# A change to a kernel

A Trainium2 kernel in raw Bass. Each change is traced through the code before it is run; then its result is given, and at the end why.

## The inputs

From the reference program:

~~~python
kernel_name = 'mk_macaron_d1_jaxref_r8_e076c8'
~~~

The reference program's inputs, by name, type and shape:

~~~text
L0_attn_hidden_states: float32 [8, 256, 256]
L0_attn_Wq: float32 [256, 192]
L0_attn_Wk: float32 [256, 192]
L0_attn_Wv: float32 [256, 384]
L0_attn_Wa: float32 [256, 6]
L0_attn_Wb: float32 [256, 6]
L0_attn_Wg: float32 [256, 384]
L0_attn_Wo: float32 [384, 256]
L0_attn_conv_wq: float32 [192, 4]
L0_attn_conv_wk: float32 [192, 4]
L0_attn_conv_wv: float32 [384, 4]
L0_attn_A_log: float32 [6]
L0_attn_dt_bias: float32 [6]
L0_attn_norm_weight: float32 [64]
L0_ffn_gate_w: float32 [8, 256]
L0_ffn_w1: float32 [8, 256, 176]
L0_ffn_w2: float32 [8, 176, 256]
L0_ffn_w3: float32 [8, 256, 176]
L0_ffn_sw1: float32 [256, 176]
L0_ffn_sw2: float32 [176, 256]
L0_ffn_sw3: float32 [256, 176]
~~~

## The kernel

This version passes the check below. Parts that the changes do not touch are left out, as marked.

~~~python
from contextlib import ExitStack
import itertools
import concourse.bass as bass
from concourse import mybir
ALU = mybir.AluOpType
ACT = mybir.ActivationFunctionType
AX_X = mybir.AxisListType.X
F32 = mybir.dt.float32
F32R = mybir.dt.float32r
BF16 = mybir.dt.bfloat16
I32 = mybir.dt.int32
P = 128
B, T, D = 8, 256, 256
CH = 32
NQ = P // CH
NG = B // NQ
NC = T // CH
NT = NG * NC
# ... lines 19 to 28 left out
H, DK, DV = 6, 32, 64
QK, VD = H * DK, H * DV
FEAT = 2 * QK + VD
FM = FEAT // P
GAB = VD + 2 * H
KO = VD // P
INST = NT * H
IH = INST // 32
SENT = (6, 3, 3)
assert sum(SENT) * 8 == INST
TAPS = 4
PAD = TAPS - 1
# ... lines 41 to 46 stand in the diff
MAXT = GTOK // P
TOP = 2
XR, YR, GR = 4, 4, 8
XS = 3
ZW = GX * D // 4
SH = [("sh", n) for n in range(NT)]
EX = [("ex", x) for x in range(NX)]
FRONT = (12, 6)
JOBS = [SH[:FRONT[f]] + EX + SH[FRONT[f]:] for f in range(2)]
NJ = NX + NT
TURNED = [[q for q in range(NJ) if f == 1 or JOBS[f][q][0] == "ex"] for f in range(2)]
EXJ = [[q for q in range(NJ) if JOBS[f][q][0] == "ex"] for f in range(2)]
# ... lines 59 to 64 left out
LN2 = 3
# ... lines 66 to 68 left out
BACK = [(m, h) for h in range(NG) for m in range(FM)]
# ... lines 70 to 75 left out
def convolved(m, h):
    return FM * h + m + 1
def back(m, h, r):
    return 2 * BACK.index((m, h)) + r + 1
def normal_bank(ph, m):
    return 2 + 4 * (m // 4) + m % 2 if ph == 1 else m % 4
def of_kind(f, kind, q):
    return sum(k == kind for k, _ in JOBS[f][:q + 1])
def turned(f, q):
    return len(TURNED[0]) * f + TURNED[f].index(q)
def used(total, ring, r):
    return (total - r + ring - 1) // ring
def shared_at(n):
# ... lines 89 to 96 stand in the diff
C_UPTO = C_LT + P
C_FULL = C_UPTO + E * E
C_SLOT = C_FULL + MAXT
C_ALL = C_SLOT + GX + 1
def constants(np):
    c = np.zeros((P, C_ALL), np.float32)
    p = np.arange(P)
    same = p[:, None] // CH == p[None, :] // CH
    c[:, C_ID:C_ID + P] = np.eye(P)
    c[:, C_TRI:C_TRI + P] = same & (p[:, None] <= p[None, :])
    c[:, C_STR:C_STR + P] = same & (p[:, None] > p[None, :])
# ... lines 108 to 114 stand in the diff
    c[:, C_ONE:C_ONE + E] = e + 0.5 - (E - 1)
    c[:, C_LT:C_LT + P] = p[:, None] < p[None, :]
    c[:, C_UPTO:C_UPTO + E * E] = (e[None, :] <= e[:, None]).reshape(1, E * E)
    c[:, C_FULL:C_FULL + MAXT] = P * np.arange(MAXT) + 0.5
    c[:, C_SLOT:C_SLOT + GX + 1] = np.arange(GX + 1) + 0.5
    return c
def macaron(nc, x, wq, wk, wv, wg, wa, wb, wo, cwq, cwk, cwv, a_log, dt_bias, nw, gate_w,
            w1, w2, w3, sw1, sw2, sw3, consts, out):
    ctx = ExitStack()
    base = (nc.sbuf_base + 63) // 64 * 64
    room = nc.sbuf_usable_end - base
    def at(name, off, shape, dt=F32):
# ... lines 127 to 133 left out
    KB = 1024
# ... lines 135 to 138 left out
    ident = at("ident", o, [P, C_ALL])
# ... lines 140 to 152 left out
    cw = at("cw", o, [P, FM, TAPS])
    o += 4 * FM * TAPS
    alog, dtb = at("alog", o, [P, H]), at("dtb", o + 32, [P, H])
    o += 64
    nwt = at("nwt", o, [P, 1])
    o += 32
    gr = at("gr", o, [P, KD, E])
    gh = at("gh", o + 4 * KD * E, [P, KD, E], F32R)
    gl = at("gl", o + 8 * KD * E, [P, KD, E], F32R)
    o += 12 * KD * E
    XN = (o + 63) // 64 * 64
    xn = at("xn", XN, [P, NT, D])
    F = XN + 4 * NT * D
    FA = XN + 4 * 4 * D
    triu = ident[:, C_TRI:C_TRI + P]
# ... lines 168 to 174 stand in the diff
    W2B = 4 * NE * D
    def weights(f, up, down):
        t = {"w13h": [], "w13l": [], "w2h": [], "w2l": []}
        for i, (name, k) in enumerate(itertools.product(("w13h", "w13l"), range(KD))):
            t[name].append(at(f"{name}{k}_{f}", up[i], [P, NE, UP], F32R))
        for i, (name, k) in enumerate(itertools.product(("w2h", "w2l"), range(2))):
            t[name].append(at(f"{name}{k}_{f}", down[i], [HH, NE, D], F32R))
        return t
    RINGS = (("xin", [P, XR, D], F32), ("xh", [P, XS, KD, P], F32R), ("xl", [P, XS, KD, P], F32R),
             ("sil", [P, 2, HID], F32), ("a", [P, 2, HID], F32), ("ah", [HH, 2, 2, P], F32R), ("al", [HH, 2, 2, P], F32R),
             ("ysb", [P, YR, D], F32), ("rows", [P, GR, D], F32))
    PICKED = (("sc", [P, NG, NC, E], F32), ("rank", [P, NG, NC, E], F32), ("less", [P, NG, NC, E], F32),
# ... lines 187 to 226 left out
    qkv = at("qkv", o, [P, NT, FEAT])
# ... lines 228 to 231 left out
    BR = o
# ... lines 233 to 245 left out
    SL = 4 * INST * CH
    assert 12 * KD * FEAT >= SL and 2 * SL <= 8 * KD * (FEAT + GAB) + 4 * B * (PAD + T)
    dec = at("dec", BR, [P, INST, CH])
    kT = at("kT", BR + SL, [P, NT, QK])
    qgT = at("qgT", BR + 2 * SL, [P, NT, QK])
    kb = at("kb", YS, [P, NT // 2, QK])
# ... lines 252 to 263 left out
    ss_qk = at("ss_qk", o, [P, NT, 2 * H])
# ... lines 265 to 271 left out
    ge = at("ge", o, [P, 3, INST])
    o += 12 * INST
    TL = o
# ... lines 275 to 283 left out
    rhsd = at("rhsd", TL, [P, INST, CH])
    ltn = at("ltn", TL, [P, INST, CH])
    sq = at("sq", TL + 4 * TOK, [P, NT // 2, P])
    ysums = [ysum0, at("ysum1", TL, [P, NT * NQ, CH])] * (FM // 2)
    ysums[FM - 1] = at("ysum5", 40 * KB, [P, NT * NQ, CH])
    o = TL + 5 * SB
    assert o >= TL + SL
    kq = at("kq", 16 * KB, [P, 2, NT, QK])
    X = at("X", 16 * KB, [P, IH, CH, CH])
    U = at("U", 16 * KB + SL, [P, IH, CH, CH])
    S = at("S", 42 * KB, [P, 2, NG, VD])
# ... lines 295 to 308 left out
    t1["yg"] = [t1["rows"][:, i, :] for i in range(GR)]
    edge = at("edge", TL + SL, [P, FM, B, PAD])
    ffn = (t0, t1)
    kept = {name: [nc.dram_tensor(f"kept_{name}{k}", [HH if name[1] == "2" else P, NE, D if name[1] == "2" else UP],
                                  F32, kind="Internal").ap() for k in range(2)]
            for name in ("w13h", "w13l", "w2h", "w2l")}
    ps = ctx.enter_context(nc.psum_tensor("ps", [P, 8, 512], F32))
    sorted_x = [nc.dram_tensor(f"sorted_x{g}", [GX * P, D], F32, kind="Internal").ap() for g in range(NG)]
    sorted_y = [nc.dram_tensor(f"sorted_y{g}", [GX * P, D], F32, kind="Internal").ap() for g in range(NG)]
    tri_out = nc.dram_tensor("tri_out", [NQ, INST, CH, CH], F32, kind="Internal").ap()
    inv_in = nc.dram_tensor("inv_in", [NQ, INST, CH, CH], F32, kind="Internal").ap()
    names = (
        "x_in0 x_in1 const_in rw_sh rw_sd rw_p0 rw_p1 rw_p2 rw_p3 rw_2 rgate rattn small_in x_out0 x_out1 tri_w tri_r inv_w tt_in0 tt_in1 "
        "init_ok zero_ok zeroed0 zeroed1 whi_sh whi_p whi_2 wlo_sh wlo_p wlo_v kept_ok back13 back2 wgt_hi wgt_lo attn_hi attn_lo wo_sc "
        "st_ok ln_var ln_sd offset_ok xn_even xn_odd tr_ok xhi_ok xlo_ok "
# ... lines 324 to 331 stand in the diff
        "ost_ok osd_ok on_ok ot_ok oh_ok ol_ok wo_ok wo_ev").split()
    s = {n: sem(n) for n in names + [f"xin{r}" for r in range(XR)] + [f"yst{r}" for r in range(YR)]
         + [f"yg{r}" for r in range(GR)]}
    def acc3(pe, dst, lh, ll, rh, rl, start, stop, **kw):
        pe.matmul(dst, ll, rh, start=start, stop=False, **kw)
        pe.matmul(dst, lh, rl, start=False, stop=False, **kw)
        return pe.matmul(dst, lh, rh, start=False, stop=stop, **kw)
    def load_x(eng, g, r):
        for q in range(NQ):
            eng.dma_start(xres[CH * q:CH * q + CH, g * NC + r:(g + 1) * NC:NG, :],
                          x[r * NQ + q, g * T // 2:(g + 1) * T // 2].rearrange("(c t) d -> t c d", t=CH)
                          ).then_inc(s[f"x_in{g}"], 16)
    def send_triangles(eng, first):
        done = 0
        for groups in SENT:
            n = slice(done * 8, (done + groups) * 8)
            done += groups
            eng.wait_ge(s["gm_ev"], done)
            for q in (first, first + 1):
                eng.dma_start(tri_out[q, n].rearrange("n s t -> s n t"),
                              ltn[CH * q:CH * q + CH, n, :]).then_inc(s["tri_w"], 16)
# ... lines 353 to 362 left out
    def _(sp):
        def load_up(e0, e1, sm):
            for k in range(KD):
                r = slice(k * P, (k + 1) * P)
                for w, sw, c in ((w1, sw1, slice(0, HID)), (w3, sw3, slice(HID, UP))):
# ... lines 368 to 379 left out
        def bring_back():
# ... lines 381 to 383 left out
            def fetch_down(name, k, c):
                es = slice(c // 2 * 3, c // 2 * 3 + 3)
# ... lines 386 to 412 left out
        def clear_sorted(g):
            sp.wait_ge(s["zero_ok"], 1)
            rows = sorted_x[g].rearrange("(p r) d -> p (r d)", p=P)
            for i in range(GX * D // ZW):
                sp.dma_start(rows[:, i * ZW:(i + 1) * ZW], zero[:, :]).then_inc(s[f"zeroed{g}"], 16)
# ... lines 418 to 449 left out
        for k in range(KD):
            r = slice(k * P, (k + 1) * P)
            sp.dma_start(wqkv_r[:, k, 0:QK], wq[r, :]).then_inc(s["rattn"], 16)
            sp.dma_start(wqkv_r[:, k, QK:2 * QK], wk[r, :]).then_inc(s["rattn"], 16)
            sp.dma_start(wqkv_r[:, k, 2 * QK:FEAT], wv[r, :]).then_inc(s["rattn"], 16)
# ... lines 455 to 459 left out
        for w, rows in ((cwq, QK), (cwk, QK), (cwv, VD)):
            done = 0
            while done < rows:
                m, p0 = divmod(row, P)
                n = min(P - p0, rows - done)
# ... lines 465 to 493 left out
    def _(pe):
# ... lines 495 to 501 left out
        def turn_pair(ph, m):
# ... lines 503 to 506 left out
            for n in (2 * m, 2 * m + 1):
                pe.wait_ge(s[("xn_even", "xn_odd")[n % 2]], NP * ph + m + 1)
                place = n % 4 if ph == 1 else n
                for k in range(KD):
                    mm = pe.transpose(ps[:, normal_bank(ph, m), k * 2 * P + (n % 2) * P:k * 2 * P + (n % 2) * P + P],
                                      xn[:, place, k * P:(k + 1) * P], ident[:, C_ID:C_ID + P])
                mm.then_inc(s["tr_ok"], 1)
        def scores(f, g):
# ... lines 515 to 517 left out
            for i in range(2):
                tok = slice((2 * g + i) * CHUNK, (2 * g + i + 1) * CHUNK)
# ... lines 520 to 523 left out
        def turn_scores(f, g):
            pe.wait_ge(s["sig_ok"], NG * f + g + 1)
            for n in range(NC):
                mm = pe.transpose(ps[:, 4 + 2 * g, n * E:(n + 1) * E], ffn[f]["scT"][0:E, g, n * P:(n + 1) * P],
                                  ident[0:E, C_ID:C_ID + E])
            mm.then_inc(s["scT_ok"], 1)
        def positions(f, g):
# ... lines 531 to 538 left out
            for n in range(NC):
                later = NC - n
                mm = pe.matmul(ps[:, bank, c0 + (n + 1) * E:c0 + (NC + 1) * E].rearrange("p (n e) -> p n e", e=E),
                               t["ones_b"][:, :], chosen[:, g, n:n + 1, :].broadcast_to((P, later, E)),
                               start=False, stop=(n == NC - 1), skip_group_check=True)
            mm.then_inc(s["pos_ok"], 1)
        def feed_forward(f):
            t = ffn[f]
            expert = {}
            def turn_in(q):
                kind, i = JOBS[f][q]
                x_ = turned(f, q)
                if kind == "ex":
                    pe.wait_ge(s[f"xin{i % XR}"], 16 * (used(NX, XR, i % XR) * f + i // XR + 1))
                    rows = t["xin"][:, i % XR, :]
                else:
                    rows = xn2[:, i, :]
# ... lines 556 to 560 left out
                for k in range(KD):
                    mm = pe.transpose(ps[:, 2 + x_ % 2, k * P:(k + 1) * P], rows[:, k * P:(k + 1) * P],
                                      ident[:, C_ID:C_ID + P])
# ... lines 564 to 591 left out
            def turn_hidden(q):
# ... lines 593 to 595 left out
                for k in range(2):
                    mm = pe.transpose(ps[0:HH, 4 + q % 2, k * P:(k + 1) * P], t["a"][:, q % 2, k * HH:(k + 1) * HH],
                                      ident[:, C_ID:C_ID + P])
# ... lines 599 to 646 left out
        def project():
# ... lines 648 to 656 left out
            def features(m, h):
                for ch in (2 * h, 2 * h + 1):
                    n = bank()
                    c = slice(ch * CHUNK, (ch + 1) * CHUNK)
                    f = slice(m * P, (m + 1) * P)
# ... lines 662 to 665 left out
            def gate_tiles(r):
                for i in (2 * r, 2 * r + 1):
                    n = bank()
                    c = slice(i * P, (i + 1) * P)
# ... lines 670 to 673 left out
            def turn(m, h):
                pe.wait_ge(s["conv_ok"], convolved(m, h))
                for r in range(2):
                    if m > 0:
                        pe.wait_ge(s["tq_ev"], back(m - 1, h, r))
                    for i in range(4):
                        n = 8 * h + 4 * r + i
                        mm = pe.transpose(ps[:, 4 + 2 * h + r, i * P:(i + 1) * P],
                                          y[:, n * NQ:(n + 1) * NQ, :].rearrange("p b t -> p (b t)"),
                                          ident[:, C_ID:C_ID + P])
# ... lines 684 to 713 left out
            gate_tiles(7)
            turn(2, 1)
            features(5, 1)
            turn(3, 1)
            decays()
            turn(FM - 2, 1)
            grams(turn)
        def decays():
            pe.wait_ge(s["pj_ev"], FM * NCHUNK + NT)
            pe.wait_ge(s["g_ok"], 1)
            gall = small["g"][:, :, :].rearrange("p n h -> p (n h)")
# ... lines 725 to 738 stand in the diff
            pe.wait_ge(s["ge_ok"], 1)
            for i in range(INST):
                n, h = divmod(i, H)
                bank = (i // 8) % 4
                if i % (INST // 2) == 0:
                    pe.wait_ge(s["kT_ok"], 1 + i // (INST // 2))
                    pe.wait_ge(s["qT_ok"], 1 + i // (INST // 2))
                    pe.wait_ge(s["qk_ok"], 1 + i // (INST // 2))
                if i % 8 == 0 and i >= 4 * 8:
                    pe.wait_ge(s["gm_ev"], i // 8 - 3)
                f = slice(h * DK, (h + 1) * DK)
                for q in range(NQ):
                    r = slice(CH * q, CH * q + CH)
                    mm = pe.matmul(ps[r, bank, (i % 8) * 2 * CH:(i % 8 + 1) * 2 * CH], kT[r, n, f], kq[r, :, n, f],
                                   start=True, stop=True)
                if i % 8 == 7:
                    mm.then_inc(s["gm_ok"], 1)
            turn(FM - 1, 1)
        def chunk_steps():
            pe.wait_ge(s["gm_ev"], INST // 8)
            pe.wait_ge(s["tq_ev"], 4 * FM)
            pe.wait_ge(s["scaled_ok"], 1)
            pe.wait_ge(s["kE_ok"], 1)
            pe.wait_ge(s["vb_ok"], 1)
            pe.wait_ge(s["wo_sc"], 3)
            def each_pair(g):
                for h in range(H):
                    for r in range(0, P, PAIR):
                        yield g * H + h, slice(r, r + PAIR), slice(h * DV, (h + 1) * DV)
# ... lines 768 to 781 left out
            def turn(c):
                pe.wait_ge(s["on_ok"], c + 1)
                for g in range(NG):
                    if c > 0:
                        pe.wait_ge(s["wo_ev"], NG * (c - 1) + g + 1)
                    for k in range(KO):
                        mm = pe.transpose(ps[:, 6 + g, k * P:(k + 1) * P],
                                          qkv[:, c * NG + g, 2 * QK + k * P:2 * QK + (k + 1) * P],
                                          ident[:, C_ID:C_ID + P])
                    mm.then_inc(s["ot_ok"], 1)
            def deltas(c, g):
                pe.wait_ge(s["R_ok"], NG * c + g + 1)
                if c > LN2:
                    pe.wait_ge(s["l2_sc"], c - LN2)
# ... lines 796 to 806 left out
                pe.wait_ge(s["dlt_ok"], NG * c + g + 1)
                pe.wait_ge(s["kE_set"], c + 1)
                for i, r, v in each_pair(g):
                    mm = pe.matmul(ps[r, g, v], kEp[r, i, :], dlt[r, g, v], start=True, stop=True)
                mm.then_inc(s["su_ok"], 1)
            def project_out(c):
                for g in range(NG):
                    pe.wait_ge(s["ol_ok"], NG * c + g + 1)
                    for k in range(KO):
                        mm = acc3(pe, ps[:, 6 + g, 0:D], oh[:, g, k, :], ol[:, g, k, :],
                                  woh[:, k, :], wol[:, k, :], k == 0, k == KO - 1)
# ... lines 818 to 824 stand in the diff
                        mm = pe.transpose(ps[:, 2, (k * NG + g) * P:(k * NG + g + 1) * P],
                                          xn2[:, c * NG + g, k * P:(k + 1) * P], ident[:, C_ID:C_ID + P])
                mm.then_inc(s["l2_t"], 1)
            def scores(c):
                pe.wait_ge(s["l2_lo"], c + 1)
                if c > 0:
                    pe.wait_ge(s["l2_sc"], c)
                for k in range(KD):
                    mm = acc3(pe, ps[0:E, 3, 0:NG * P], gh[:, k, :], gl[:, k, :], xhi2[:, k, :], xlo2[:, k, :],
                              k == 0, k == KD - 1)
                mm.then_inc(s["l2_s"], 1)
            def turn_scores(c):
                pe.wait_ge(s["l2_sT"], c + 1)
                for g in range(NG):
                    mm = pe.transpose(ps[:, 3, g * E:(g + 1) * E], sT2[0:E, g * P:(g + 1) * P],
                                      ident[0:E, C_ID:C_ID + E])
                mm.then_inc(s["l2_st"], 1)
            for c in range(NC + LN2 + 1):
# ... lines 843 to 849 left out
                if c > LN2:
                    turn_scores(c - LN2 - 1)
# ... lines 852 to 859 left out
                if LN2 <= c < NC + LN2:
                    turn_rows(c - LN2)
# ... lines 862 to 867 left out
                if LN2 <= c < NC + LN2:
                    scores(c - LN2)
# ... lines 870 to 883 left out
    def _(act):
        def deviation_of(ph, g):
            act.wait_ge(s["ln_var"], NG * ph + g + 1)
            cs = slice(g * NC, (g + 1) * NC)
# ... lines 888 to 925 left out
        def high_pair(p):
            act.wait_ge(s[f"rw_p{p}"], 16 * 4)
            es = slice(2 * p, 2 * p + 2)
# ... lines 929 to 934 left out
        def keep(i):
# ... lines 936 to 940 left out
            es = slice(i // 4, i // 4 + 1) if i < 4 * NE else slice((i - 4 * NE) // 4 * 3, (i - 4 * NE) // 4 * 3 + 3)
# ... lines 942 to 1014 left out
        def convolve():
# ... lines 1016 to 1019 left out
            def silu_turned(m, h):
                for r in range(2):
                    n = 8 * h + 4 * r
                    act.wait_ge(s["tq_ok"], back(m, h, r))
                    act.activation(qkv[:, n:n + 4, m * P:(m + 1) * P],
# ... lines 1025 to 1027 left out
            half = [slice(h * NT * NQ // 2, (h + 1) * NT * NQ // 2) for h in range(NG)]
            def features(m, h):
# ... lines 1030 to 1045 left out
                act.activation(ysums[m][:, half[h], :], cb[:, m % 2, half[h], PAD:], ACT.Copy,
                               scale=cw[:, m, PAD:PAD + 1]).then_inc(s["tap_ok"], 1)
# ... lines 1048 to 1054 left out
            def squares(m, h):
                act.wait_ge(s["tq_ev"], back(m, h, 1))
                if 3 * h + m > 0:
                    act.wait_ge(s["l2_ss"], 3 * h + m)
                act.activation(sq[:, :, :], qkv[:, h * NT // 2:(h + 1) * NT // 2, m * P:(m + 1) * P],
                               ACT.Square).then_inc(s["sq_ok"], 1)
            def decay_and_beta():
                act.wait_ge(s["z_ok"], 1)
                act.activation(small["ez"][:, :, :], small["az"][:, :, :], ACT.Exp, scale=-1.0).then_inc(s["ez_ok"], 1)
                act.activation(small["eb"][:, :, :], ab[:, :, H:2 * H], ACT.Exp, scale=-1.0).then_inc(s["ez_ok"], 1)
                act.activation(alog[:, :], alog[:, :], ACT.Exp).then_inc(s["ez_ok"], 1)
                act.wait_ge(s["w_ok"], 1)
                act.activation(small["lnw"][:, :, :], small["w"][:, :, :], ACT.Ln).then_inc(s["lnw_ok"], 1)
                act.wait_ge(s["l2_ss"], 6)
                act.activation(ss_qk[:, :, 0:H], ss_qk[:, :, 0:H], ACT.Sqrt, scale=float(DK)).then_inc(s["l2_sd"], 1)
                act.activation(ss_qk[:, :, H:2 * H], ss_qk[:, :, H:2 * H], ACT.Sqrt).then_inc(s["l2_sd"], 1)
# ... lines 1071 to 1109 left out
            act.wait_ge(s["cum_ok"], 1)
            act.activation(ge[:, :, :].rearrange("p r i -> p (r i)"), ps[:, 0, 0:3 * INST],
                           ACT.Exp).then_inc(s["ge_ok"], 1)
            per = 512 // CH
            for r in range(INST // per):
                act.wait_ge(s["cum_ok"], r + 2)
                act.activation(dec[:, r * per:(r + 1) * per, :].rearrange("p i t -> p (i t)"), ps[:, (1 + r) % 4, :],
                               ACT.Exp).then_inc(s["dec_ok"], 1)
            silu_turned(FM - 2, 1)
            send_triangles(act, 2)
            silu_turned(FM - 1, 1)
            act.wait_ge(s["tq_ev"], 4 * FM)
            act.wait_ge(s["beta_ok"], 1)
            for n in range(NT):
                for h in range(H):
                    vv = qkv[:, n, 2 * QK + h * DV:2 * QK + (h + 1) * DV]
# ... lines 1126 to 1131 left out
        def chunk_steps():
            flat = "p n h -> p (n h)"
            def outputs(c):
                act.wait_ge(s["o_ok"], c + 1)
                act.wait_ge(s["R_ok"], NG * (c + 1))
                for g in range(NG):
                    e = act.copy(qkv[:, c * NG + g, 2 * QK:FEAT], ps[:, 4 + g, 0:VD])
# ... lines 1139 to 1155 left out
            def set_decayed(c):
                if c > 0:
                    act.wait_ge(s["o_ok"], c)
                on_diagonals(decp, dec[:, c * PER:(c + 1) * PER, :]).then_inc(s["dec_set"], 1)
# ... lines 1160 to 1163 left out
            def deviation(c):
                cs = slice(c * NG * H, (c + 1) * NG * H)
                act.wait_ge(s["ost_ok"], c + 1)
                act.activation(small["ostd"][:, :, :].rearrange(flat)[:, cs],
                               small["orms"][:, :, :].rearrange(flat)[:, cs], ACT.Sqrt).then_inc(s["osd_ok"], 1)
            def rows(c):
                act.wait_ge(s["l2_off"], c + 1)
                for n in range(c * NG, (c + 1) * NG):
                    act.activation(xn2[:, n, :], xres[:, n, :], ACT.Identity, bias=offset[:, n:n + 1],
                                   scale=rstd[:, n:n + 1]).then_inc(s["l2_xn"], 1)
# ... lines 1174 to 1178 left out
                act.copy(sT2[0:E, :], ps[0:E, 3, 0:NG * P]).then_inc(s["l2_sT"], 1)
            def row_deviation(c):
                act.wait_ge(s["l2_var"], c + 1)
                ns = slice(c * NG, (c + 1) * NG)
                act.activation(stdev[:, ns], vareps[:, ns], ACT.Sqrt).then_inc(s["l2_dev"], 1)
            act.wait_ge(s["sides_ok"], 1)
            act.wait_ge(s["scaled_ok"], 1)
            act.wait_ge(s["gm_ev"], INST // 8)
            set_grown(1)
            set_decayed(0)
            for c in range(NC + LN2 + 1):
                if 0 < c <= NC:
# ... lines 1191 to 1206 stand in the diff
                if c == NC - 1:
                    sigmoid2(0)
                if 2 <= c < NC + 2:
                    row_deviation(c - 2)
            sigmoid2(1)
        for g in range(NG):
            load_x(act, g, 1)
            if g == 0:
                act.dma_start(ident[:, :], consts[:, :]).then_inc(s["const_in"], 16)
        act.wait_ge(s["rgate"], 32)
        act.copy(gh[:, :, :], gr[:, :, :]).then_inc(s["wgt_hi"], 1)
# ... lines 1218 to 1234 left out
    def _(pool):
        def constants_for_positions(f):
# ... lines 1237 to 1239 left out
            pool.tensor_copy(t["before_b"][:, :], ident[:, C_LT:C_LT + P]).then_inc(s["init_ok"], 1)
# ... lines 1241 to 1248 left out
        def low_pair(p):
            t = ffn[0]
            pool.wait_ge(s["whi_p"], p + 1)
            es = slice(2 * p, 2 * p + 2)
# ... lines 1253 to 1256 left out
        def dispatch(f, g):
# ... lines 1258 to 1263 left out
            rows = (xn, xn2)[f]
            for n in range(NC):
                for k in range(TOP):
                    pool.indirect_dma_start(
                        sorted_x[g][:, :], bass.IndirectOffsetOnAxis(ap=ffn[f]["posi"][:, g, n * TOP + k:n * TOP + k + 1], axis=0),
                        rows[:, g * NC + n, :], None).then_inc(s[f"disp{g}"], 16)
# ... lines 1270 to 1282 left out
        def attention():
            first, last = NT * NQ // 2, NT * NQ
            def halo(m):
                pool.wait_ge(s["pj_ev"], evictions("F", m, 1))
                pool.wait_ge(s["edge_ok"], m + 1)
                if m >= 2:
                    pool.wait_ge(s["conv_ok"], convolved(m - 2, 1))
                pool.tensor_copy(cb[:, m % 2, first:first + B, 0:PAD], edge[:, m, :, :])
                pool.tensor_copy(cb[:, m % 2, first + B:last, 0:PAD],
                                 cb[:, m % 2, first:last - B, CH:CH + PAD]).then_inc(s["halo_ok"], 1)
            for m in range(FM - 1):
                halo(m)
            pool.wait_ge(s["g_ok"], 1)
            pool.wait_ge(s["conv_ok"], convolved(3, 1))
            pool.wait_ge(s["l2_ss"], 6)
            gall = small["g"][:, :, :].rearrange("p n h -> p (n h)")
# ... lines 1299 to 1321 stand in the diff
            kv = qkv[:, :, QK:2 * QK].rearrange("p n (h d) -> p n h d", h=H)
            pool.tensor_tensor(kv, kv, ge[:, 1, :].rearrange("p (n h) -> p n h", h=H).unsqueeze(3).broadcast_to(
                (P, NT, H, DK)), ALU.mult).then_inc(s["kE_ok"], 1)
            pool.wait_ge(s["gm_ok"], INST // 8)
            pool.memset(U[:, :, :, :], 0.0).then_inc(s["u_init"], 1)
            pool.wait_ge(s["u_init"], 1)
            pool.memset(U[:, :, :, :].rearrange("p h s t -> p h (s t)")[:, :, 0:CH * CH:CH + 1],
                        1.0).then_inc(s["u_init"], 1)
        def zero_pairs():
            pool.wait_ge(s["tq_ok"], 4 * FM)
            pool.memset(ttp[:, :, :, :], 0.0)
# ... lines 1333 to 1342 left out
        def set_scaled(c):
            for q in range(NQ):
                blocks_of = kEp[CH * q:CH * q + CH, :, q % 2 * CH:q % 2 * CH + CH]
                e = pool.tensor_copy(
                    blocks_of.rearrange("p (g h) d -> p g h d", g=NG),
                    qkv[CH * q:CH * q + CH, c * NG:(c + 1) * NG, QK:2 * QK].rearrange("p g (h d) -> p g h d", h=H))
# ... lines 1349 to 1360 left out
        def first_rows():
# ... lines 1362 to 1364 left out
            for c in range(CH - 1):
                rows, cols = min(c + 1, POOL_ROWS), CH - 1 - c
                tmp = tmpP[:, :, 0:rows * cols].rearrange("p h (j i) -> p h j i", j=rows)
                pool.tensor_tensor(tmp, X[:, :, c:c + 1, c + 1:CH].broadcast_to((P, IH, rows, cols)),
                                   U[:, :, 0:rows, c:c + 1].broadcast_to((P, IH, rows, cols)),
                                   ALU.mult).then_inc(s["row_ok"], 1)
                done += 1
                pool.wait_ge(s["row_ok"], done)
                dst = U[:, :, 0:rows, c + 1:CH]
# ... lines 1374 to 1400 left out
        pool.wait_ge(s["kE_ok"], 1)
# ... lines 1402 to 1413 left out
    def _(v):
        chain = [0]
        def link(ins):
            chain[0] += 1
            ins.then_inc(s["dch"], 1)
            v.wait_ge(s["dch"], chain[0])
        def layernorm_stats(ph, g):
            cs = slice(g * NC, (g + 1) * NC)
# ... lines 1422 to 1432 left out
        def normals(ph, g):
            cs = slice(g * NC, (g + 1) * NC)
            v.wait_ge(s["ln_sd"], NG * ph + g + 1)
            link(v.reciprocal(rstd[:, cs], stdev[:, cs]))
            v.scalar_tensor_tensor(out=offset[:, cs], in0=moments[:, cs, 0], scalar=-1.0, in1=rstd[:, cs],
                                   op0=ALU.mult, op1=ALU.mult).then_inc(s["offset_ok"], 1)
# ... lines 1439 to 1444 left out
        def normal(ph, n):
            if ph == 1 and n >= 4:
                v.wait_ge(s["tr_ok"], NT * ph + n - 3)
            v.tensor_scalar(xn[:, n % 4 if ph == 1 else n, :], xres[:, n, :], moments[:, n, 0:1], rstd[:, n:n + 1],
                            ALU.subtract, ALU.mult).then_inc(s["xn_even"], 1)
# ... lines 1450 to 1453 left out
        def low_part(ph, m):
# ... lines 1455 to 1457 left out
            c = slice(m * 2 * P, (m + 1) * 2 * P)
# ... lines 1459 to 1463 left out
        def low_pair(p):
            t = ffn[0]
            v.wait_ge(s["whi_p"], p + 1)
            es = slice(2 * p, 2 * p + 2)
# ... lines 1468 to 1479 left out
        def rank_experts(f, g):
# ... lines 1481 to 1484 left out
            pick = ident[:, C_TWO:C_TWO + E].unsqueeze(1).broadcast_to((P, NC, E))
            v.wait_ge(s["sig_ok"], NG * f + g + 1)
            link(v.tensor_tensor(gt, sc.unsqueeze(2).broadcast_to((P, NC, E, E)),
                                 sc.unsqueeze(3).broadcast_to((P, NC, E, E)), ALU.is_ge))
            link(v.tensor_tensor(gt.rearrange(flat), gt.rearrange(flat), tie.unsqueeze(1).broadcast_to((P, NC, E * E)),
                                 ALU.mult))
# ... lines 1491 to 1495 left out
        def weigh_experts(f, g):
            t = ffn[f]
            sc, rank, m01, mt = (t[n][:, g] for n in ("sc", "rank", "m01", "mt"))
            pick = ident[:, C_TWO:C_TWO + E].unsqueeze(1).broadcast_to((P, NC, E))
            pick1 = ident[:, C_ONE:C_ONE + E].unsqueeze(1).broadcast_to((P, NC, E))
# ... lines 1501 to 1503 left out
            link(v.tensor_tensor(mt, m01, sc.unsqueeze(2).broadcast_to((P, NC, TOP, E)), ALU.mult))
# ... lines 1505 to 1508 left out
            link(v.scalar_tensor_tensor(out=t["c01"][:, g], in0=t["s01"][:, g], scalar=2.5 * 0.5,
                                        in1=t["rden"][:, g].unsqueeze(2).broadcast_to((P, NC, TOP)),
                                        op0=ALU.mult, op1=ALU.mult))
        def place_rows(f, g):
# ... lines 1513 to 1516 left out
            rows = ps[:, bank, c0:c0 + NC * E].rearrange("p (n e) -> p n e", e=E)
            total = ps[:, bank, c0 + NC * E:c0 + (NC + 1) * E]
            link(v.tensor_tensor(t["full"][:, g], total.unsqueeze(2).broadcast_to((P, E, MAXT)),
                                 ident[:, C_FULL:C_FULL + MAXT].unsqueeze(1).broadcast_to((P, E, MAXT)), ALU.is_gt))
            link(v.tensor_reduce(t["tiles"][:, g], t["full"][:, g], AX_X, ALU.add))
            link(v.tensor_tensor(t["run"][:, g], upto, t["tiles"][:, g].unsqueeze(1).broadcast_to((P, E, E)), ALU.mult))
            link(v.tensor_reduce(t["ends"][:, g], t["run"][:, g], AX_X, ALU.add))
            link(v.tensor_tensor(t["starts"][:, g], t["ends"][:, g], t["tiles"][:, g], ALU.subtract))
            link(v.scalar_tensor_tensor(out=t["posb"][:, g], in0=t["starts"][:, g].unsqueeze(1).broadcast_to((P, NC, E)),
                                        scalar=float(P), in1=rows, op0=ALU.mult, op1=ALU.add))
            link(v.tensor_tensor(mt, m01, t["posb"][:, g].unsqueeze(2).broadcast_to((P, NC, TOP, E)), ALU.mult))
            link(v.tensor_reduce(t["s01"][:, g], mt, AX_X, ALU.add))
            v.tensor_copy(t["posi"][:, g, :], t["s01"][:, g].rearrange("p n k -> p (n k)")).then_inc(s["posi_ok"], 1)
            link(v.tensor_tensor(t["own"][:, :, :], ident[:, C_SLOT:C_SLOT + GX].unsqueeze(2).broadcast_to((P, GX, E)),
                                 t["ends"][:, g].unsqueeze(1).broadcast_to((P, GX, E)), ALU.is_gt))
# ... lines 1532 to 1537 left out
        def feed_forward(f):
            t = ffn[f]
            def product(q):
# ... lines 1541 to 1543 left out
                v.tensor_tensor(t["a"][:, q % 2, :], t["sil"][:, q % 2, :], ps[:, q % 2, HID:UP],
                                ALU.mult).then_inc(s["a_ok"], 1)
# ... lines 1546 to 1556 left out
            def add_shared(q):
# ... lines 1558 to 1561 left out
                v.scalar_tensor_tensor(out=xres[:, n, :], in0=ps[:, 6 + q % 2, 0:D], scalar=0.5, in1=xres[:, n, :],
                                       op0=ALU.mult, op1=ALU.add).then_inc(s["sh_ok"], 1)
            def combine(n):
                g, c = divmod(n, NC)
                v.wait_ge(s["sh_ok"], shared_at(n) if f == 0 else NT + (FRONT[1] if FRONT[1] <= n < NC else n + 1))
                for k in range(TOP):
                    slot = (n * TOP + k) % GR
                    v.wait_ge(s[f"yg{slot}"], 16 * (used(NT * TOP, GR, slot) * f + n * TOP // GR + 1))
                    ins = v.scalar_tensor_tensor(out=xres[:, n, :], in0=t["yg"][slot][:, :], scalar=t["c01"][:, g, c, k:k + 1],
                                                 in1=xres[:, n, :], op0=ALU.mult, op1=ALU.add)
# ... lines 1572 to 1620 left out
        def convolve(combine):
            m_ = small
            blocks_of = [slice(h * NT * NQ // 2, (h + 1) * NT * NQ // 2) for h in range(NG)]
            def tap(m, h, i):
                link(v.scalar_tensor_tensor(out=ysums[m][:, blocks_of[h], :], in0=cb[:, m % 2, blocks_of[h], i:i + CH],
                                            scalar=cw[:, m, i:i + 1], in1=ysums[m][:, blocks_of[h], :],
                                            op0=ALU.mult, op1=ALU.add))
            def taps(m, h):
                v.wait_ge(s["tap_ok"], convolved(m, h))
                if h == 1:
                    v.wait_ge(s["halo_ok"], m + 1)
                for i in range(1, PAD):
                    tap(m, h, i)
            def last_tap(m, h):
                if m > 0:
                    v.wait_ge(s["tq_ok"], back(m - 1, h, 1))
                v.scalar_tensor_tensor(out=y[:, blocks_of[h], :], in0=cb[:, m % 2, blocks_of[h], 0:CH], scalar=cw[:, m, 0:1],
                                       in1=ysums[m][:, blocks_of[h], :], op0=ALU.mult, op1=ALU.add).then_inc(s["conv_ok"], 1)
            def square_sums(m, h):
                per = P // DK
                v.wait_ge(s["sq_ok"], 3 * h + m + 1)
                v.tensor_reduce(ss_qk[:, h * NT // 2:(h + 1) * NT // 2, m * per:(m + 1) * per],
                                sq[:, :, :].rearrange("p n (h d) -> p n h d", d=DK), AX_X,
                                ALU.add).then_inc(s["l2_ss"], 1)
            def softplus_in():
                v.wait_ge(s["pj_ev"], evictions("G", 7))
                v.tensor_tensor(m_["z"][:, :, :], ab[:, :, 0:H], dtb[:, :].unsqueeze(1).broadcast_to((P, NT, H)),
# ... lines 1648 to 1650 left out
                v.scalar_tensor_tensor(out=m_["az"][:, :, :], in0=m_["z"][:, :, :], scalar=-1.0,
                                       in1=m_["z"][:, :, :], op0=ALU.mult, op1=ALU.max).then_inc(s["z_ok"], 1)
            def softplus_mid():
                v.wait_ge(s["ez_ok"], 3)
                link(v.tensor_scalar(m_["w"][:, :, :], m_["ez"][:, :, :], 1.0, None, ALU.add))
                v.tensor_scalar(m_["isone"][:, :, :], m_["w"][:, :, :], 1.0, None, ALU.is_equal).then_inc(s["w_ok"], 1)
                link(v.tensor_scalar(m_["eb"][:, :, :], m_["eb"][:, :, :], 1.0, None, ALU.add))
                v.reciprocal(m_["beta"][:, :, :], m_["eb"][:, :, :]).then_inc(s["beta_ok"], 1)
            def decay():
                v.wait_ge(s["lnw_ok"], 1)
                v.wait_ge(s["w_ok"], 1)
# ... lines 1662 to 1665 left out
                link(v.tensor_tensor(m_["lnw"][:, :, :], m_["lnw"][:, :, :], m_["ez"][:, :, :], ALU.mult))
                link(v.tensor_tensor(m_["lnw"][:, :, :], m_["lnw"][:, :, :], m_["w"][:, :, :], ALU.mult))
                link(v.scalar_tensor_tensor(out=m_["sp"][:, :, :], in0=m_["z"][:, :, :], scalar=0.0,
                                            in1=m_["lnw"][:, :, :], op0=ALU.max, op1=ALU.add))
                v.scalar_tensor_tensor(out=m_["g"][:, :, :], in0=m_["sp"][:, :, :], scalar=-1.0,
                                       in1=alog[:, :].unsqueeze(1).broadcast_to((P, NT, H)),
                                       op0=ALU.mult, op1=ALU.mult).then_inc(s["g_ok"], 1)
            taps(0, 0)
            last_tap(0, 0)
# ... lines 1675 to 1677 left out
            last_tap(1, 0)
# ... lines 1679 to 1681 left out
            last_tap(2, 0)
# ... lines 1683 to 1687 left out
            last_tap(3, 0)
# ... lines 1689 to 1694 left out
            last_tap(4, 0)
            taps(5, 0)
            square_sums(2, 0)
            last_tap(5, 0)
            taps(0, 1)
            last_tap(0, 1)
            taps(1, 1)
            last_tap(1, 1)
            taps(2, 1)
            last_tap(2, 1)
            square_sums(0, 1)
            taps(3, 1)
            last_tap(3, 1)
            square_sums(1, 1)
            softplus_in()
            square_sums(2, 1)
            softplus_mid()
            taps(4, 1)
            decay()
            last_tap(4, 1)
            v.wait_ge(s["l2_sd"], 2)
            v.reciprocal(ss_qk[:, :, :], ss_qk[:, :, :]).then_inc(s["unit_ok"], 1)
            v.wait_ge(s["unit_ok"], 1)
# ... lines 1718 to 1754 stand in the diff
            q4 = qkv[:, :, 0:QK].rearrange("p n (h d) -> p n h d", d=DK)
            G4 = ge[:, 0, :].rearrange("p (n h) -> p n h", h=H)
            v.wait_ge(s["qk_ok"], 2)
            link(v.tensor_tensor(small["bG"][:, :, :], small["beta"][:, :, :], G4, ALU.mult))
            link(v.tensor_tensor(q4, q4, G4.unsqueeze(3).broadcast_to((P, NT, H, DK)), ALU.mult))
            v.transpose(qgT[:, :, :], qkv[:, :, 0:QK]).then_inc(s["scaled_ok"], 1)
        def triangles():
            from_start()
            v.wait_ge(s["u_init"], 2)
            v.wait_ge(s["tri_r"], 16)
            for c in range(POOL_ROWS, CH - 1):
                rows, cols = c + 1 - POOL_ROWS, CH - 1 - c
                tmp = tmpU[:, :, 0:rows * cols].rearrange("p h (j i) -> p h j i", j=rows)
                mine = slice(POOL_ROWS, c + 1)
                link(v.tensor_tensor(tmp, X[:, :, c:c + 1, c + 1:CH].broadcast_to((P, IH, rows, cols)),
                                     U[:, :, mine, c:c + 1].broadcast_to((P, IH, rows, cols)), ALU.mult))
# ... lines 1771 to 1775 left out
        def chunk_steps():
# ... lines 1777 to 1779 left out
            def residues(c):
                for g in range(NG):
                    n = c * NG + g
                    vb = qkv[:, n, 2 * QK:FEAT]
# ... lines 1784 to 1787 left out
                    link(v.tensor_tensor(tmpR[:, g, :].rearrange("p (h d) -> p h d", h=H),
                                         ps[:, g, 0:VD].rearrange("p (h d) -> p h d", h=H),
                                         small["bG"][:, n, :].unsqueeze(2).broadcast_to((P, H, DV)), ALU.mult))
                    v.tensor_tensor(R[:, g, :], vb, tmpR[:, g, :], ALU.subtract).then_inc(s["R_ok"], 1)
                if 0 < c < NC - 1:
                    gt = ge[:, 2, :].rearrange("p (n h) -> p n h", h=H)[:, c * NG:(c + 1) * NG, :].unsqueeze(3).broadcast_to(
                        (P, NG, H, DV))
                    link(v.tensor_tensor(tmpS[:, :, :].rearrange(heads, h=H), S[:, c % 2, :, :].rearrange(heads, h=H), gt,
                                         ALU.mult))
# ... lines 1797 to 1802 left out
            def mean_square(c):
                cs = slice(c * NG * H, (c + 1) * NG * H)
                ov = qkv[:, c * NG:(c + 1) * NG, 2 * QK:FEAT]
# ... lines 1806 to 1808 left out
                link(v.tensor_tensor(osq[:, :, :], ov, ov, ALU.mult))
                link(v.tensor_reduce(rms, osq[:, :, :].rearrange("p g (h d) -> p (g h) d", h=H), AX_X, ALU.add))
                v.tensor_scalar(rms, rms, 1.0 / DV, EPS, ALU.mult, ALU.add).then_inc(s["ost_ok"], 1)
# ... lines 1812 to 1819 left out
            def normalize(c):
                ov = qkv[:, c * NG:(c + 1) * NG, 2 * QK:FEAT]
# ... lines 1822 to 1825 left out
                r4 = std.rearrange("p (g h) -> p g h", g=NG).unsqueeze(3).broadcast_to((P, NG, H, DV))
                link(v.tensor_tensor(ov4, ov4, r4, ALU.mult))
                v.tensor_tensor(ov, ov, silug[:, c * NG:(c + 1) * NG, :], ALU.mult).then_inc(s["on_ok"], 1)
# ... lines 1829 to 1833 left out
            def statistics(c):
                v.wait_ge(s["wo_ev"], NG * (c + 1))
                ns = slice(c * NG, (c + 1) * NG)
# ... lines 1837 to 1843 left out
            def scale_rows(c):
                ns = slice(c * NG, (c + 1) * NG)
                v.wait_ge(s["l2_dev"], c + 1)
                link(v.reciprocal(rstd[:, ns], stdev[:, ns]))
                v.scalar_tensor_tensor(out=offset[:, ns], in0=moments[:, ns, 0], scalar=-1.0, in1=rstd[:, ns],
                                       op0=ALU.mult, op1=ALU.mult).then_inc(s["l2_off"], 1)
# ... lines 1850 to 1858 left out
            for c in range(NC + LN2 + 1):
                if c < NC:
                    residues(c)
                if c > LN2:
                    raw_scores(c - LN2 - 1)
                if LN2 <= c < NC + LN2:
                    scale_rows(c - LN2)
# ... lines 1866 to 1873 left out
                if LN2 <= c < NC + LN2:
                    low_rows(c - LN2)
# ... lines 1876 to 1901 left out
        v.tensor_scalar(wo_r[:, :, :], wo_r[:, :, :], nwt[:, 0:1], None, ALU.mult).then_inc(s["wo_sc"], 1)
# ... lines 1903 to 1920 left out
def kernel(**inputs):
# ... lines 1922 to 1927 left out
    for name in [f"L0_attn_{n}" for n in _INS] + [f"L0_ffn_{n}" for n in _FFN] + ["constants"]:
        a = constants(_np) if name == "constants" else _np.asarray(inputs[name])
        if name in ("L0_attn_A_log", "L0_attn_dt_bias"):
            a = _np.broadcast_to(a[None, :], (P, H))
# ... lines 1932 to 1942 left out
~~~

## The check

Each version is built for the chip and then run in the instruction-level simulator with its race detector on. The run must end, and the outputs must be finite and agree with the reference within bounds. A version can fail by a data race, a semaphore race, a deadlock, NaN or inf, wrong values, a read of memory that it has not written, or a refusal by the build. The simulator fills memory that was never written with NaN and refuses most reads of bytes that still belong to an earlier tile. The race detector takes semaphore waits and drains, with what follows from them, as order. Queue order serves between TensorE's matmuls and transposes, except in the row-tile case below; on another engine it does not order a compute instruction's write after an earlier compute instruction's read, whatever the distance. It also counts as data races, when nothing orders them, two engines on one PSUM bank and 32-partition quadrant, reads included; two matmuls from different row tiles of one tiling mode into one bank and quadrant; and two Pool instructions in which different Q7 cores both read or both write the same 16 partitions, the cores being counted from each operand's start partition. A wait on an engine's compute instruction covers its earlier compute instructions. Most reads of SBUF or PSUM bytes last written under another tensor's name are refused, padding included.

## Change 1, to the kernel above

~~~diff
--- before.py
+++ after.py
@@ -41,6 +41,7 @@
 PAIR = 2 * CH
 POOL_ROWS = 3
 EPS = 1e-5
+OUTSIDE = -30000.0
 GTOK = NC * P
 GX = 2 * GTOK // P + E - 1
 NX = NG * GX
@@ -89,8 +90,8 @@
     return [i for kind, i in JOBS[0] if kind == "sh"].index(n) + 1
 C_ID, C_TRI, C_STR, C_BLK = 0, P, 2 * P, 3 * P
 C_INC = 4 * P
-C_NST = C_INC + CH
-C_TIE = C_NST + CH
+C_OUT = C_INC + CH
+C_TIE = C_OUT + CH
 C_TWO = C_TIE + E * E
 C_ONE = C_TWO + E
 C_LT = C_ONE + E
@@ -108,7 +109,7 @@
     c[:, C_BLK:C_BLK + P] = same
     t = np.arange(CH)
     c[:, C_INC:C_INC + CH] = (p % CH)[:, None] <= t[None, :]
-    c[:, C_NST:C_NST + CH] = -1.0 * ((p % CH)[:, None] < t[None, :])
+    c[:, C_OUT:C_OUT + CH] = OUTSIDE * ((p % CH)[:, None] > t[None, :])
     e = np.arange(E)
     c[:, C_TIE:C_TIE + E * E] = (e[None, :] < e[:, None]).reshape(1, E * E)
     c[:, C_TWO:C_TWO + E] = e + 0.5 - (E - 2)
@@ -168,7 +169,7 @@
     strict = ident[:, C_STR:C_STR + P]
     blocks = ident[:, C_BLK:C_BLK + P]
     incl = ident[:, C_INC:C_INC + CH]
-    nstrict = ident[:, C_NST:C_NST + CH]
+    outside = ident[:, C_OUT:C_OUT + CH]
     tie = ident[:, C_TIE:C_TIE + E * E]
     upto = ident[:, C_UPTO:C_UPTO + E * E].rearrange("p (a b) -> p a b", a=E)
     W13B = 4 * NE * UP
@@ -324,8 +325,8 @@
         "sc_ok sig_ok scT_ok chosen_ok pos_ok posi_ok owner_ok disp0 disp1 "
         "t1_ok xh_ok xl_ok up_ok silu_ok a_ok t2_ok ah_ok al_ok dn_ok y_ok sh_ok cmb_ok "
         "edge_ok cbz pj_ok pj_ev halo_ok tap_ok conv_ok tq_ok tq_ev dch "
-        "sq_ok l2_ss l2_sd unit_ok q_unit z_ok ez_ok w_ok lnw_ok g_ok beta_ok "
-        "cum_ok ge_ok rhsd_ok dec_ok kb_ok qk_ok kT_ok qT_ok mask_ok gm_ok gm_ev scaled_ok kE_ok "
+        "sq_ok l2_ss l2_sd unit_ok k_unit q_unit z_ok ez_ok w_ok lnw_ok g_ok beta_ok "
+        "cum_ok ge_ok rhsd_ok dec_ok kb_ok qk_ok kT_ok qT_ok gm_ok gm_ev scaled_ok kE_ok "
         "u_init row_ok inv_ok vb_ok pz_ok sides_ok kT_set kE_set dec_set qg_set "
         "r_ok R_ok d_ok dlt_ok o_ok o_ev su_ok S_ok "
         "l2_var l2_dev l2_off l2_xn l2_t l2_hi l2_lo l2_s l2_sT l2_st l2_sc "
@@ -725,14 +726,21 @@
             for r, m in enumerate((triu, strict, blocks)):
                 mm = pe.matmul(ps[:, 0, r * INST:(r + 1) * INST], m, gall, start=True, stop=True)
             mm.then_inc(s["cum_ok"], 1)
-            pe.wait_ge(s["rhsd_ok"], 1)
             per = 512 // CH
-            for r in range(INST // per):
+            def shut(r):
                 if r == 3:
                     pe.wait_ge(s["ge_ok"], 1)
                 if r > 3:
                     pe.wait_ge(s["dec_ok"], r - 3)
-                pe.matmul(ps[:, (1 + r) % 4, :], strict, rhsd[:, r * per:(r + 1) * per, :], start=True,
+                pe.matmul(ps[:, (1 + r) % 4, :], ident[:, C_ID:C_ID + P],
+                          outside.unsqueeze(1).broadcast_to((P, per, CH)), start=True, stop=False)
+            for r in range(3):
+                shut(r)
+            pe.wait_ge(s["rhsd_ok"], 1)
+            for r in range(INST // per):
+                if r >= 3:
+                    shut(r)
+                pe.matmul(ps[:, (1 + r) % 4, :], strict, rhsd[:, r * per:(r + 1) * per, :], start=False,
                           stop=True).then_inc(s["cum_ok"], 1)
         def grams(turn):
             pe.wait_ge(s["dec_ok"], INST * CH // 512)
@@ -818,7 +826,7 @@
                     mm.then_inc(s["wo_ok"], 1)
             def turn_rows(c):
                 pe.wait_ge(s["l2_xn"], NG * (c + 1))
-                if c + LN2 >= NC:
+                if c + LN2 >= NC - 1:
                     pe.wait_ge(s["dlt_ok"], NG * NC)
                 for g in range(NG):
                     for k in range(KD):
@@ -1191,16 +1199,16 @@
                     outputs(c - 1)
                 if 2 <= c < NC + 2:
                     high(c - 2)
+                if LN2 <= c < NC + LN2:
+                    rows(c - LN2)
                 if c < NC:
                     deltas(c)
                 if 0 < c < NC:
                     set_decayed(c)
+                if 0 < c <= NC:
+                    deviation(c - 1)
                 if 0 < c < NC - 1:
                     set_grown(c + 1)
-                if LN2 <= c < NC + LN2:
-                    rows(c - LN2)
-                if 0 < c <= NC:
-                    deviation(c - 1)
                 if LN2 <= c < NC + LN2:
                     high_rows(c - LN2)
                     raw_scores(c - LN2)
@@ -1299,23 +1307,6 @@
             pool.tensor_tensor(rhsd[:, :, :], gall.unsqueeze(2).broadcast_to((P, INST, CH)),
                                incl.unsqueeze(1).broadcast_to((P, INST, CH)), ALU.mult).then_inc(s["rhsd_ok"], 1)
             halo(FM - 1)
-            pool.wait_ge(s["unit_ok"], 1)
-            for r in range(2):
-                half = slice(r * NT // 2, (r + 1) * NT // 2)
-                q4 = qkv[:, half, 0:QK].rearrange("p n (h d) -> p n h d", d=DK)
-                pool.tensor_tensor(q4, q4, ss_qk[:, half, 0:H].unsqueeze(3).broadcast_to((P, NT // 2, H, DK)),
-                                   ALU.mult).then_inc(s["q_unit"], 1)
-            half, banks = INST // 2, INST * CH // 1024
-            for r in range(2):
-                pool.wait_ge(s["cum_ok"], 1 + (r + 1) * banks)
-                pool.wait_ge(s["dec_ok"], (r + 1) * banks)
-                d = dec[:, r * half:(r + 1) * half, :]
-                pool.tensor_tensor(ltn[:, r * half:(r + 1) * half, :], d,
-                                   nstrict.unsqueeze(1).broadcast_to((P, half, CH)),
-                                   ALU.mult).then_inc(s["mask_ok"], 1)
-                pool.wait_ge(s["mask_ok"], 2 * r + 1)
-                pool.tensor_tensor(d, d, incl.unsqueeze(1).broadcast_to((P, half, CH)),
-                                   ALU.mult).then_inc(s["mask_ok"], 1)
             pool.wait_ge(s["kT_ok"], 2)
             pool.wait_ge(s["kb_ok"], 2)
             pool.wait_ge(s["ge_ok"], 1)
@@ -1718,37 +1709,64 @@
             v.wait_ge(s["pj_ev"], FM * NCHUNK + NT)
             v.wait_ge(s["conv_ok"], convolved(4, 1))
             v.wait_ge(s["beta_ok"], 1)
-            for r in range(2):
+            def parts(r):
                 half = slice(r * NT // 2, (r + 1) * NT // 2)
-                k4 = qkv[:, half, QK:2 * QK].rearrange("p n (h d) -> p n h d", d=DK)
-                link(v.tensor_tensor(k4, k4, ss_qk[:, half, H:2 * H].unsqueeze(3).broadcast_to((P, NT // 2, H, DK)),
-                                     ALU.mult))
+                split = "p n (h d) -> p n h d"
+                return half, qkv[:, half, 0:QK].rearrange(split, d=DK), qkv[:, half, QK:2 * QK].rearrange(split, d=DK)
+            def units(r):
+                half, q4, k4 = parts(r)
+                v.tensor_tensor(k4, k4, ss_qk[:, half, H:2 * H].unsqueeze(3).broadcast_to((P, NT // 2, H, DK)),
+                                ALU.mult).then_inc(s["k_unit"], 1)
+                v.tensor_tensor(q4, q4, ss_qk[:, half, 0:H].unsqueeze(3).broadcast_to((P, NT // 2, H, DK)),
+                                ALU.mult).then_inc(s["q_unit"], 1)
+                v.wait_ge(s["k_unit"], r + 1)
                 v.transpose(kT[:, half, :], qkv[:, half, QK:2 * QK]).then_inc(s["kT_ok"], 1)
+            def weighted_keys(r):
+                half, q4, k4 = parts(r)
                 if r > 0:
                     v.wait_ge(s["qT_ok"], r)
                 v.tensor_tensor(kb[:, :, :].rearrange("p n (h d) -> p n h d", h=H), k4,
                                 small["beta"][:, half, :].unsqueeze(3).broadcast_to((P, NT // 2, H, DK)),
                                 ALU.mult).then_inc(s["kb_ok"], 1)
+            def turned_queries(r):
+                half, q4, k4 = parts(r)
+                v.wait_ge(s["q_unit"], r + 1)
+                v.transpose(kq[:, 1, half, :], qkv[:, half, 0:QK]).then_inc(s["qk_ok"], 1)
+            def turned_weighted(r):
+                half, q4, k4 = parts(r)
                 v.wait_ge(s["kb_ok"], r + 1)
                 v.transpose(kq[:, 0, half, :], kb[:, :, :]).then_inc(s["qT_ok"], 1)
-                v.wait_ge(s["q_unit"], r + 1)
-                v.transpose(kq[:, 1, half, :], qkv[:, half, 0:QK]).then_inc(s["qk_ok"], 1)
-            v.wait_ge(s["tap_ok"], 2 * FM)
-            v.wait_ge(s["halo_ok"], FM)
-            for r in range(INST // 8):
-                if r % (INST // 16) == 0:
-                    v.wait_ge(s["mask_ok"], 2 + 2 * (r // (INST // 16)))
+            def gram(r):
+                v.wait_ge(s["dec_ok"], r // 2 + 1)
                 v.wait_ge(s["gm_ok"], r + 1)
                 b = ps[:, r % 4, :].rearrange("p (i w t) -> p i w t", i=8, w=2)
                 c = slice(8 * r, 8 * r + 8)
-                v.tensor_tensor(ltn[:, c, :], ltn[:, c, :], b[:, :, 0, :], ALU.mult)
+                v.scalar_tensor_tensor(out=ltn[:, c, :], in0=dec[:, c, :], scalar=-1.0, in1=b[:, :, 0, :],
+                                       op0=ALU.mult, op1=ALU.mult)
                 v.tensor_tensor(dec[:, c, :], dec[:, c, :], b[:, :, 1, :], ALU.mult).then_inc(s["gm_ev"], 1)
-                if r == 3:
-                    tap(5, 1, 1)
-                if r == 5:
-                    tap(5, 1, 2)
-                if r == 7:
-                    last_tap(5, 1)
+            units(0)
+            weighted_keys(0)
+            turned_queries(0)
+            turned_weighted(0)
+            units(1)
+            gram(0)
+            gram(1)
+            weighted_keys(1)
+            gram(2)
+            gram(3)
+            turned_queries(1)
+            gram(4)
+            turned_weighted(1)
+            gram(5)
+            v.wait_ge(s["tap_ok"], 2 * FM)
+            v.wait_ge(s["halo_ok"], FM)
+            tap(5, 1, 1)
+            gram(6)
+            tap(5, 1, 2)
+            gram(7)
+            last_tap(5, 1)
+            for r in range(8, INST // 8):
+                gram(r)
         def from_start():
             v.wait_ge(s["ge_ok"], 1)
             v.wait_ge(s["conv_ok"], 2 * FM)
~~~

### Trace

1. The diff, hunk by hunk.
- `OUTSIDE = -30000.0` is new. `C_NST` becomes `C_OUT`, same width CH=32, so later constant offsets keep their values.
- The constant table holds -30000 where p%32 > t, in place of the -1 strict mask. `nstrict` becomes `outside`.
- Semaphores: `k_unit` is added, `mask_ok` removed.
- PE `decays`: each bank (1+r)%4 first gets identity @ outside with start=True, then the strict @ rhsd matmul with start=False.
- PE `turn_rows`: the `dlt_ok` wait begins one step earlier.
- ACT `chunk_steps`: `rows` and `deviation` move earlier.
- Pool: the q scaling and the two mask multiplies of `ltn` and `dec` go, with the waits on `unit_ok`, `cum_ok`, `dec_ok` and `mask_ok`.
- DVE: q scaling, the k/q transposes and the gram evictions are interleaved. The gram now writes `ltn` from `dec` and PSUM, then updates `dec` in place.

2. Numbers: NT=16, H=6, INST=96, IH=3, so there are 12 gram groups of 8. per=16, so there are 6 decay batches. QK=192, and q and k fill feature blocks m=0..2.

3. PE `decays`. Do the early `shut(0..2)` calls overwrite live PSUM? They use banks 1, 2, 3 after `pe.wait_ge(s["pj_ev"], FM * NCHUNK + NT)`, and the old r=0..2 matmuls had the same bank guards. r=3 uses bank 0 behind `ge_ok`. r=4 uses bank 1 behind `dec_ok` 1, and r=5 uses bank 2 behind `dec_ok` 2. Each pair accumulates in its own bank, so one start never clears another open group. The two matmuls cover the same 512 fp32 columns (16 × 32), one whole bank. Start then no-start on the same full region adds, which gives outside + decay. The `cum_ok` increment remains on the second matmul, six plus one in all.

4. Values of the mask. For p%32 > t the exponent is about -30000, so Exp gives 0. Otherwise 0 is added and `dec` equals the old `dec * incl`. `ltn` formerly had strict p < t; it now also holds the diagonal. Does the inverse read the diagonal? Both printed readers take `X[:, :, c:c + 1, c + 1:CH]`, strictly above it, and U's diagonal is set to 1.0. The extra values are not used there.

5. `ltn` and `rhsd` share TL. Can a gram write `ltn` while PE still reads `rhsd`? `gram(r)` waits `gm_ok` r+1, and PE's `grams` begins with `dec_ok` ≥ 6, which follows all six decay matmuls. Closed. `ltn` is no longer read in place, only written, so no stale name is read. `send_triangles` waits `gm_ev`, whose increment sits on the instruction after the `ltn` write and covers it.

6. Moved q scaling. DVE writes q4 after `unit_ok` 1, itself after `l2_sd` 2. ACT issues those square roots after `l2_ss` 6, which follows the squares of every m=0..2 in both halves. The evictions and squares of q and k are thus finished. `k_unit` r+1 guards the k transpose and `q_unit` r+1 the q transpose. `weighted_keys(r)` reads k4 after that `k_unit` wait. Overwriting `kb` at r=1 waits `qT_ok` 1. These are ordered.

7. Can DVE and PE wait on each other in the grams? PE groups 0..5 need `kT_ok`, `qT_ok` and `qk_ok` at 1. Group 4 also needs `gm_ev` 1 and group 5 `gm_ev` 2. DVE issues `gram(0)` to `gram(3)` beforehand. `gram(4)` needs `gm_ok` 5, available once `gm_ev` is 1. Group 6 needs all three at 2 and `gm_ev` 3. `kT_ok` 2 comes from `units(1)`, `qk_ok` 2 before `gram(4)`, and `qT_ok` 2 before `gram(5)`. Group 11 needs `gm_ev` 8, given by `gram(7)`. `last_tap(5, 1)` needs `tq_ok` for `turn(4, 1)`, which PE issues after `decays()` and before `grams`. No cycle.

8. Inside one gram, r=0, c = 0..7. First instruction: `v.scalar_tensor_tensor(out=ltn[:, c, :], in0=dec[:, c, :], ...)` reads `dec[:, 0:8, :]`. Next: `v.tensor_tensor(dec[:, c, :], dec[:, c, :], b[:, :, 1, :], ALU.mult)` writes the same bytes. Is the write ordered after the first instruction's read? Both are on the Vector engine. The first has no `then_inc` and is not wrapped in `link`, and nothing waits between them. The check takes waits and drains as order, and outside TensorE queue order does not order a write after an earlier read, whatever the distance. `dec_ok` and `gm_ok` are awaited before both instructions and cannot order one after the other.

9. Could the Vector pipeline flush close it? The Trainium skill's VectorE page describes the DRAIN after each operation as a start-to-start gap and not a data-visibility fence. The code places no explicit drain instruction here either. What did the removed Pool code do? It read `d` into `ltn`, then had `pool.wait_ge(s["mask_ok"], 2 * r + 1)` before `d = d * incl`. That wait ordered this kind of read before the write, and it left with the block. The old DVE pair had no such overlap, since its first instruction read `ltn` and PSUM but not `dec`. The overlap therefore is new. It repeats for r=5 (instances 40..47) and r=11 (88..95), so all 12 grams have it.

10. The rest of Pool. After the removal, Pool's kE product waits `kT_ok` 2, `kb_ok` 2 and `ge_ok` 1, which cover the DVE writes and reads of k. The U memset waits `gm_ok` 12, after the last gram read of kq.

11. `turn_rows` and the ACT order. At iteration 7 (row step 4) PE needs `dlt_ok` 16, from ACT `deltas(7)`. ACT issues `rows(4)` first, and that needs `l2_off` 5 from DVE `scale_rows(4)`, whose `l2_dev` 5 came from ACT at iteration 6. Whether PE's own `deltas(7)` precedes `turn_rows(4)` is in lines left out, so no claim rests on it. Both come long after the grams.

12. Weighing. The decay mask, the aliasing at TL, the q scaling and the gram semaphore counts hold. The unordered overwrite of `dec` behind the Vector read in `gram(r)` is present on every schedule from the first gram, and is met before the chunk steps. The forecast is a data race on `dec` between the `scalar_tensor_tensor` read and the `tensor_tensor` write.

Verdict before the run: it fails with a data race (chance of passing: 6 in 100).

### Result

The version passed the check. It also gave the right result on a Trainium2 chip.

## Why change 1 passed

A near version failed with a data race:

~~~text
PsumBankConflict: PSUM bank conflict (core 0): PE WRITE(ps) and the earlier Activation READ(ps) both use PSUM bank 2, partitions 0-31, and nothing orders them: the earlier instruction is Activation instruction #657 and engine PE is only synchronized with Activation instructions through #656.
Prior Instruction I-9879 : ACT TensorCopy wait:S[d_ok]>=15 out=[dt.float32@dlt_154_set:[[768, 128], [1, 384]]] in=[dt.float32@ps_set+1024:[[4096, 128], [1, 384]]]  update:S[dlt_ok]++1
[cut]
~~~

From that version to this one:

~~~diff
--- before.py
+++ after.py
@@ -827,5 +827,5 @@
             def turn_rows(c):
                 pe.wait_ge(s["l2_xn"], NG * (c + 1))
-                if c + LN2 >= NC:
+                if c + LN2 >= NC - 1:
                     pe.wait_ge(s["dlt_ok"], NG * NC)
                 for g in range(NG):
~~~

The place most easily broken is PSUM bank 2 in `turn_rows`. ACT now issues `rows(c - LN2)` before `deltas(c)`. `pe.wait_ge(s["l2_xn"], NG * (c + 1))` therefore no longer covers ACT's PSUM read of the same iteration. At iteration 7, `turn_rows(4)` writes `ps[:, 2, ...]`, and `if c + LN2 >= NC - 1:` makes PE wait for `dlt_ok` 16, which follows both reads in `deltas(7)`.

The near version had `>= NC`, so `turn_rows(4)` (4 + 3 = 7) skipped that wait. Its message fits: the ACT copy waits `d_ok` 15 = 2·7 + 1, reads `ps` at element 1024 (bank 2, 512 per bank), and increments `dlt_ok`. PE was synchronized only through #656, one ACT instruction short. The PE write is likely a transpose of `turn_rows(4)`; the message does not name the function. Before the reordering, `rows` came after `deltas`, so `l2_xn` supplied the order. The rule comes from the check and the PSUM page: two engines on one bank and quadrant need an order.

The in-place `dec` pair in `gram` was accepted. No printed line or message says why.

The trace in hindsight. Step 12 went wrong. It made certain "The unordered overwrite of `dec` behind the Vector read in `gram(r)`". The stated rule does read that way, and no wait stands between the two instructions. The passing version has the pair but not a failure.

Step 9 also used the VectorE page's DRAIN warning too broadly. The page measures stale reads after writes. It also says the next op does not start until the pipe empties, though a next op that is not held starts earlier. The `dec` pair is a write after a read, with the same pattern on both sides. That would have lowered certainty, without proving the checker's verdict.

Step 11 reached the real risk but tested only for a cycle. It never asked what the changed condition protects. The printed `rows` move, `l2_xn` wait, bank 2 transpose and `NC - 1` show that.

To carry over. When an instruction that signals another engine moves ahead of a PSUM read, check which waits relied on the signal to cover that read, and recount the first iteration that needs a direct wait.
